# A change to a kernel

A Trainium2 kernel in raw Bass. Each change is traced through the code before it is run; then its result is given, and at the end why.

## The inputs

From the reference program:

~~~python
kernel_name = 'mk_seq_preln_d2_jaxref_r8_526a00'
~~~

The reference program's inputs, by name, type and shape:

~~~text
L0_attn_x: float32 [8, 256, 256]
L0_attn_weight_qkv: float32 [3072, 256]
L0_attn_weight_proj: float32 [256, 2048]
L0_ffn_weight: float32 [256, 256]
L0_ffn_bias: float32 [256]
L0_ffn_ln_gamma: float32 [256]
L0_ffn_ln_beta: float32 [256]
L1_attn_W_in: float32 [768, 256]
L1_attn_b_in: float32 [768]
L1_attn_W_out: float32 [256, 256]
L1_attn_b_out: float32 [256]
L1_ffn_wq_gate: int32 [704, 256]
L1_ffn_s_gate: float32 [704]
L1_ffn_wq_up: int32 [704, 256]
L1_ffn_s_up: float32 [704]
L1_ffn_wq_down: int32 [256, 704]
L1_ffn_s_down: float32 [256]
~~~

## The kernel

This version passes the check below. Parts that the changes do not touch are left out, as marked.

~~~python
from contextlib import ExitStack
import numpy as np
import concourse.bass as bass
from concourse import mybir
F32 = mybir.dt.float32
F32R = mybir.dt.float32r
I32 = mybir.dt.int32
ALU = mybir.AluOpType
ACT = mybir.ActivationFunctionType
AX = mybir.AxisListType
P = 128
NB = 8
S = 256
D = 256
KT = D // P
ST = S // P
NH = 16
NG = 4
DH = 128
J = NH // 2
HEADS_PER_GROUP = NH // NG
SCALE = float(1.0 / np.sqrt(np.float32(DH)))
EPS = 1e-5
MASKED = -3.0e38
HID = 704
ZERO_POINT = 128.0
HT = -(-HID // P)
HLAST = HID - (HT - 1) * P
CH = 1024
NRAW = 7
PASSES = ((0, 0), (0, 1), (1, 0))
def build(nc, x_in, wk_in, wv_in, wq_in, wp_in, wt_in, gb_in, bias_in, bin_in, win_in, wout_in, wgu_in, sgu_in,
          wd_in, rope_in, out):
    with ExitStack() as ctx:
        def sb(name, shape, dt=F32):
            return ctx.enter_context(nc.sbuf_tensor(name, shape, dt))
        def sem(name):
            return ctx.enter_context(nc.semaphore(name))
# ... lines 39 to 97 left out
        hidden = [rawf[:, 512 * (i + 1):512 * (i + 2)] for i in range(2)]
        scaled = (y, qkv[:, 0, 0, 0:2 * D].rearrange("p (t d) -> p t d", t=ST))
        biases = sb("biases", [P, 3, D])
        b_in = sb("b_in", [P, 3 * D])
# ... lines 102 to 118 left out
        bank = [ctx.enter_context(nc.psum_tensor(f"bank{i}", [P, 512], F32)) for i in range(8)]
# ... lines 120 to 128 left out
        s_st = sem("ln_stats")
        s_mo = sem("ln_moments")
        s_var = sem("ln_variance_plus_eps")
        s_rs = sem("ln_rstd")
# ... lines 133 to 178 left out
        s_fst = sem("ternary_ln_stats")
        s_fmo = sem("ternary_ln_moments")
        s_fvar = sem("ternary_ln_variances_joined")
        s_frs = sem("ternary_ln_rstd")
        s_fn = sem("ternary_xn_ready")
        s_fb = sem("ternary_bias_added")
        s_fT = sem("ternary_xT_in_psum")
        s_fz = sem("ternary_z_ready")
        s_fhi = sem("ternary_z_hi")
        s_flo = sem("ternary_z_lo")
        s_fp = sem("ternary_out_in_psum")
        s_fa = sem("ternary_added")
        s_ln = sem("linear_xn_ready")
        s_lres = sem("linear_residual_ready")
        s_lres1 = sem("linear_residual_half")
        s_lT = sem("linear_xT_in_psum")
        s_lhi = sem("linear_xT_hi")
        s_llo = sem("linear_xT_lo")
        s_lp = sem("linear_qkv_in_psum")
        s_le = sem("linear_qkv_ready")
        s_lc = sem("rope_cosine_products")
        s_lv = sem("linear_v_ready")
        s_bhi = sem("v_bias_hi")
        s_blo = sem("v_bias_split")
        s_lr1 = sem("rope_sine_products")
        s_lrs = sem("linear_residual_scale")
        s_lr = sem("rope_done")
        s_lsq = sem("k_norm_squared")
        s_lkb = sem("k_norm_bounded")
        s_lki = sem("k_inv_ready")
        s_lkv = sem("kv_ready")
        s_lA = sem("A_in_psum")
        s_lY = sem("linear_y_ready")
        s_lyT = sem("linear_yT_in_psum")
        s_lyhi = sem("linear_yT_hi")
        s_lylo = sem("linear_yT_lo")
        s_lo = sem("linear_out_in_psum")
        s_la = sem("linear_added")
        s_gn = sem("gated_xn_ready")
        s_gT = sem("gated_xT_in_psum")
        s_ghi = sem("gated_xT_hi")
        s_glo = sem("gated_xT_lo")
        s_gg = sem("gate_in_psum")
        s_gu_ = sem("up_in_psum")
        s_gs = sem("gate_ready")
        s_gh = sem("hidden_ready")
        s_ghh = sem("hidden_hi")
        s_ghl = sem("hidden_lo")
        s_gd = sem("down_in_psum")
        s_gsc = sem("down_scaled")
        s_ga = sem("gated_added")
        s_carrier = sem("wait_carrier")
        s_out = sem("out_stored")
        x_v = x_in.rearrange("b (t p) d -> b p t d", p=P)
        out_v = out.rearrange("b (t p) d -> b p t d", p=P)
        EARLY = ["k", ("q", 0), "v", ("q", 1)]
        LATE = [("p", 0), ("q", 2), ("p", 1), ("q", 3), ("p", 2), ("p", 3)]
        CHUNKS = EARLY[:3] + LATE[:1] + EARLY[3:] + LATE[1:]
        def chunk_parts(c):
            if c == "k":
                return wk_in, [big[:, a * CH:(a + 1) * CH] for a in range(2)]
            if c == "v":
                return wv_in, [big[:, (2 + a) * CH:(3 + a) * CH] for a in range(2)]
            if c[0] == "q":
                at = 4 + 2 * c[1]
                return wq_in[c[1]], [big[:, (at + a) * CH:(at + 1 + a) * CH] for a in range(2)]
            return wp_in[c[1]], [wp[:, c[1], a].rearrange("p h n -> p (h n)") for a in range(2)]
        def piece(src, room, first, last, rows=P):
            return src[0:rows, first:last], [part[0:rows, first:last] for part in room], rows
        in_room = [big[:, a * 1536:(a + 1) * 1536] for a in range(2)]
        gu_room = [big[:, 3072 + a * 4 * HID:3072 + (a + 1) * 4 * HID] for a in range(2)]
        out_room = [w1[:, (2 + 2 * a) * D:(4 + 2 * a) * D] for a in range(2)]
        down_room = [down[:, a].rearrange("p i n -> p (i n)") for a in range(2)]
        LAYER_WEIGHTS = [
            piece(raw_in, in_room, 0, 768), piece(raw_in, in_room, 768, 1536),
            piece(raw_gu, gu_room, 0, 2 * HID), piece(raw_gu, gu_room, 2 * HID, 4 * HID),
            piece(raw_out, out_room, 0, 512),
            piece(raw_d, down_room, 0, (HT - 1) * D), piece(raw_d, down_room, (HT - 1) * D, HT * D, HLAST),
        ]
        IN0, IN1, GU0, GU1, OUT, DOWN0, DOWN1 = range(7)
        LANDED = {IN0: (0, 16), IN1: (0, 16), OUT: (1, 16), GU0: (2, 16), GU1: (2, 16), DOWN0: (3, 32), DOWN1: (3, 32)}
        INTS = (GU0, GU1, DOWN0, DOWN1)
        def wait_apart(eng, semaphore, value):
            eng.wait_ge(semaphore, value)
            if not isinstance(value, int):
                eng.sem_inc(s_carrier, 1)
        def ahead(n, j, steps):
            return (n, j + steps) if j + steps < J else (n + 1, j + steps - J)
        def ternary_bank(n):
            return bO if isinstance(n, int) and n == NB - 1 else bM
        def v_bank(n, t):
            return ((bQ, bM) if isinstance(n, int) and n == 0 else (bT0, bT1))[t][:, 0:D]
        def z_of(n):
            return z_parts[isinstance(n, int) and n == NB - 1]
        def f32(ap):
            return ap.bitcast(F32)
        block = ctx.enter_context(nc.Block())
        @block.sync
        def _(sp):
            sp.dma_start(x[:, 0:ST, :], x_v[0]).then_inc(s_x[0], 16)
            for n, c in enumerate(CHUNKS):
                if n >= NRAW:
                    old = CHUNKS[n - NRAW]
                    sp.wait_ge(*((s_wsplit, EARLY.index(old) + 1) if old in EARLY else (s_wpool, LATE.index(old) + 1)))
                sp.dma_start(raw[:, n % NRAW, :], chunk_parts(c)[0]).then_inc(s_raw[n], 16)
                if n == 3:
                    sp.dma_start(x[:, ST:2 * ST, :], x_v[1]).then_inc(s_x[1], 16)
            sp.dma_start(raw_t, wt_in).then_inc(s_rawt, 16)
            for b in range(2, NB):
                sp.dma_start(x[:, ST * b:ST * (b + 1), :], x_v[b]).then_inc(s_x[b], 16)
            for dst, src in ((biases, bias_in), (b_in, bin_in), (gamma_beta, gb_in), (s_gu, sgu_in), (rope, rope_in)):
                sp.dma_start(dst[:], src).then_inc(s_tab, 16)
            sp.wait_ge(s_wsplit, len(EARLY))
            sp.wait_ge(s_wpool, len(LATE))
            sp.dma_start(raw_in, win_in).then_inc(s_rawl[0], 16)
            sp.dma_start(raw_out, wout_in).then_inc(s_rawl[1], 16)
            sp.dma_start(raw_gu.bitcast(I32), wgu_in).then_inc(s_rawl[2], 16)
            wd = raw_d.bitcast(I32).rearrange("p (i n) -> p i n", i=HT)
            sp.dma_start(wd[:, 0:HT - 1, :], wd_in[0:(HT - 1) * P, :].rearrange("(i p) n -> p i n", p=P)).then_inc(s_rawl[3], 16)
            sp.dma_start(wd[0:HLAST, HT - 1, :], wd_in[(HT - 1) * P:HID, :]).then_inc(s_rawl[3], 16)
            for b in range(NB):
                sp.wait_ge(s_ga, b + 3)
                sp.dma_start(out_v[b], x[:, ST * b:ST * (b + 1), :]).then_inc(s_out, 16)
            sp.wait_ge(s_out, 16 * NB)
        @block.gpsimd
        def _(pool):
            pool.memset(ident[:], 0.0).then_inc(s_const, 1)
            pool.memset(mask[:], 0.0).then_inc(s_const, 1)
            pool.memset(exponent[:, :], -0.5)
            pool.memset(ones[:, :], 1.0)
            pool.memset(lo_sums[:, :], 0.0)
            pool.wait_ge(s_const, 2)
            pool.affine_select(out=ident[:], in_=ident[:], compare_op=ALU.not_equal, fill=1.0, base=0,
                               pattern=[[-1, P]], channel_multiplier=1).then_inc(s_const, 1)
            pool.affine_select(out=mask[:, P:2 * P], in_=mask[:, P:2 * P], compare_op=ALU.is_ge, fill=MASKED,
                               base=0, pattern=[[-1, P]], channel_multiplier=1).then_inc(s_const, 1)
            def inv_std(call):
                wait_apart(pool, s_mo, call + 1)
                pool.tensor_scalar(variance[:, :], moments[:, :, 1], EPS, None, ALU.add).then_inc(s_var, 1)
                pool.wait_ge(s_var, call + 1)
                pool.tensor_tensor(rstd[:, :], variance[:, :], exponent[:, 0:ST], ALU.pow).then_inc(s_rs, 1)
            def inv_std_twice(n):
                wait_apart(pool, s_fvar, n + 1)
                pool.tensor_tensor(t_rstd[:, :], t_variance[:, :], exponent[:, 0:ST], ALU.pow).then_inc(s_frs, 1)
            def add_row(n, row):
                xs = x[:, bass.ds(ST * n, ST), :]
                return pool.tensor_tensor(xs, xs, biases[:, row:row + 1, :].to_broadcast([P, ST, D]), ALU.add)
            def ternary_bias(n):
                wait_apart(pool, s_fn, n + 1)
                add_row(n, 0).then_inc(s_fb, 1)
            def rotate(n, q, t):
                u = ST * n + t
                qk = qkv[:, q, t, 0:2 * D].rearrange("p (c d) -> p c d", c=2)[:, :, 0:P]
                pairs = qk.rearrange("p c (i e) -> p c i e", e=2)
                sin = rope[:, 1, t].rearrange("p c (i e) -> p c i e", e=2)
                turned = rot2[:, t].rearrange("p c (i e) -> p c i e", e=2)
                wait_apart(pool, s_le, u + 1)
                for e in range(2):
                    m = pool.tensor_tensor(turned[:, :, :, e], pairs[:, :, :, 1 - e], sin[:, :, :, e], ALU.mult)
                m.then_inc(s_lr1, 1)
                wait_apart(pool, s_lr1, u + 1)
                wait_apart(pool, s_lc, u + 1)
                pool.tensor_tensor(qk, rot1[:, t], rot2[:, t], ALU.add).then_inc(s_lr, 1)
            def k_inverse(n):
                wait_apart(pool, s_lsq, n + 1)
                pool.tensor_scalar(k_bound[:, :], k_norm[:, :], 1e-24, None, ALU.max).then_inc(s_lkb, 1)
                pool.wait_ge(s_lkb, n + 1)
                pool.tensor_tensor(k_inv[:, :], k_bound[:, :], exponent[:, 0:ST], ALU.pow).then_inc(s_lki, 1)
            def linear_bias(n):
                wait_apart(pool, s_lres1, n + 1)
                add_row(n, 1).then_inc(s_lres, 1)
            def normalise(n, j):
                wait_apart(pool, s_ri, J * n + j + 1)
                for r, (a, b) in enumerate(((0, P), (P, 3 * P))):
                    m = pool.tensor_scalar(prob[:, j % 2, 0, a:b], prob[:, j % 2, 0, a:b], rowinv[:, j % 2, r:r + 1], None, ALU.mult)
                m.then_inc(s_pn0, 1)
            def late_lo(i):
                n = CHUNKS.index(LATE[i])
                hi, lo = chunk_parts(LATE[i])[1]
                pool.wait_ge(s_raw[n], 16)
                pool.wait_ge(s_wph, i + 1)
                pool.tensor_tensor(lo, raw[:, n % NRAW, :], f32(hi), ALU.subtract).then_inc(s_wpool, 1)
            def gated_weights_lo(n, count):
                src, (high, low), _ = LAYER_WEIGHTS[n]
                pool.wait_ge(s_lwhi, n + 1)
                m = pool.tensor_tensor(low, src, f32(high), ALU.subtract)
                if count:
                    m.then_inc(s_gwlo, 1)
# ... lines 367 to 380 left out
                        linear_bias(0)
                        gated_weights_lo(GU0, False)
                    if j == 6 and last:
                        gated_weights_lo(GU1, True)
                        linear_bias(1)
                    if isinstance(n, int) and n == 0 and j + 2 < len(LATE):
                        late_lo(j + 2)
            inv_std(0)
            late_lo(0)
            normalise(0, 0)
            late_lo(1)
            normalise(0, 1)
            batch(0, False)
            pool.wait_ge(s_tab, 16 * 5)
            with pool.Fori(1, NB - 1) as n:
                batch(n, False)
            batch(NB - 1, True)
            def linear(n, q, last):
                rotate(n, q, 0)
                inv_std(NB + 2 + n)
                rotate(n, q, 1)
                if isinstance(n, int) and n == 1:
                    ternary_bias(NB - 1)
                k_inverse(n)
                if not last:
                    linear_bias(n + 2)
            linear(0, 0, False)
            inv_std_twice(NB - 1)
            linear(1, 1, False)
            with pool.Fori(1, NB // 2 - 1) as m:
                for q in range(2):
                    linear(2 * m + q, q, False)
            for q in range(2):
                linear(NB - 2 + q, q, True)
            def finish(b, q):
                xs = x[:, bass.ds(ST * b, ST), :]
                wait_apart(pool, s_gsc, b + 1)
                pool.tensor_tensor(xs, xs, scaled[q][:, :, :], ALU.add).then_inc(s_ga, 1)
            pool.sem_inc(s_ga, 2)
            def gated(m, first, last):
                if not last:
                    inv_std(2 * NB + 2 * m + 2)
                if not first:
                    for q in range(2):
                        finish(2 * m - 2 + q, q)
                if not last:
                    inv_std(2 * NB + 2 * m + 3)
            gated(0, True, False)
            with pool.Fori(1, NB // 2 - 1) as m:
                gated(m, False, False)
            gated(NB // 2 - 1, False, True)
            for q in range(2):
                finish(NB - 2 + q, q)
        def mm3(pe, out, lhs, rhs, first, last, passes=PASSES):
            for i, (a, b) in enumerate(passes):
                m = pe.matmul(out, lhs(a), rhs(b), start=first and i == 0, stop=last and i == len(passes) - 1,
                              skip_group_check=True)
            return m
        @block.tensor
        def _(pe):
            def transposes(out, src):
                for k in range(KT):
                    for t in range(ST):
                        m = pe.transpose(out[:, k * S + t * P:k * S + (t + 1) * P], src[:, t, k * P:(k + 1) * P], ident[:])
                return m
            def x_transpose(n):
                pe.wait_ge(s_xn, n + 1)
                if not (isinstance(n, int) and n == 0):
                    pe.wait_ge(*((s_half, 1) if isinstance(n, int) and n == 1 else (s_fa, n - 1)))
                transposes(bM, xn).then_inc(s_xTp, 1)
            def k_project(n, half):
                if half == 0:
                    pe.wait_ge(s_xlo, n + 1)
                else:
                    pe.wait_ge(s_klo, 2 * n + 1)
                for i in range(2):
                    g = 2 * half + i
                    for k in range(KT):
                        m = mm3(pe, bM[:, i * S:(i + 1) * S], lambda a: wk[:, a, k, g * DH:(g + 1) * DH],
                                lambda a: xT[:, a, k, :], k == 0, k == KT - 1)
                m.then_inc(s_kp, 1)
            def v_project(n, t):
                if t == 0:
                    pe.wait_ge(s_klo, 2 * n + 2)
                else:
                    pe.wait_ge(s_vlo, 2 * n + 1)
                for k in range(KT):
                    m = mm3(pe, bM[:, :], lambda a: xT[:, a, k, t * P:(t + 1) * P], lambda a: wv[:, a, k, :],
                            k == 0, k == KT - 1)
                m.then_inc(s_vp, 1)
            def q_project(n, j):
                if not (isinstance(n, int) and n == 0 and j == 0):
                    pe.wait_ge(s_qlo, J * n + j)
                for i in range(2):
                    h = 2 * j + i
                    for k in range(KT):
                        m = mm3(pe, bQ[:, i * S:(i + 1) * S],
                                lambda a: wq[:, h // 4, a, k, (h % 4) * DH:(h % 4 + 1) * DH],
                                lambda a: xT[:, a, k, :], k == 0, k == KT - 1)
                m.then_inc(s_qp, 1)
            def scores(n, j):
                t, g = J * n + j, 2 * j // HEADS_PER_GROUP
                pe.wait_ge(s_qlo, t + 1)
                pe.wait_ge(s_klo, 2 * n + 1 + g // 2)
# ... lines 485 to 532 left out
            def weights(n, early=0, late=0):
                if isinstance(n, int) and n == 0:
                    if early:
                        pe.wait_ge(s_wsplit, early)
                    if late:
                        pe.wait_ge(s_wpool, late)
            def batch(n, last):
                for j in range(J):
# ... lines 541 to 545 left out
                    if isinstance(n, int) and n == 0:
                        if j == 2:
                            pe.wait_ge(s_vlo, 2)
                            pe.wait_ge(s_abs, 1)
                            pe.matmul(bM[:, 0:1], ones[:, :], abs_sum[:, 0:1], start=True, stop=True).then_inc(s_absp, 1)
                    elif j == 3:
                        ternary(n - 1, bM)
                    if j in (5, 6) and not last:
# ... lines 554 to 560 left out
                    if j == 4:
                        linear_transpose(0) if last else x_transpose(n + 1)
                    attend(n, j)
                    if j >= 6 and last:
# ... lines 565 to 568 left out
                if not last:
                    v_project(n + 1, 0)
                else:
                    linear_transpose(1)
                out_project(n, J - 1)
            def ternary_transpose(n):
                pe.wait_ge(s_fn, n + 1)
                transposes(ternary_bank(n), txn).then_inc(s_fT, 1)
# ... lines 577 to 587 left out
            def linear_transpose(n):
                pe.wait_ge(s_ln, n + 1)
                if isinstance(n, int) and n == 0:
                    pe.wait_ge(s_fa, NB - 1)
                else:
                    pe.wait_ge(s_llo, n)
                if isinstance(n, int) and n == 1:
                    pe.wait_ge(s_lv, ST)
                transposes(bM, xn).then_inc(s_lT, 1)
            def linear_qkv(n, q, t):
                pe.wait_ge(s_llo, n + 1)
                if isinstance(n, int) and n == 0:
                    pe.wait_ge(s_blo, 1)
                    pe.wait_ge(s_lwlo, 2)
                    pe.wait_ge(s_mx, 2 * J * NB)
                    pe.wait_ge(s_qlo, J * NB)
                else:
                    pe.wait_ge(s_le, ST * n - ST + t + 1)
                    pe.wait_ge(s_lv, ST * n - ST + t + 1)
                for out, a0, a1 in ((bQK[t][:, :], 0, 2 * D), (v_bank(n, t), 2 * D, 3 * D)):
                    for k in range(KT):
                        m = mm3(pe, out, lambda a: xTs[q][:, a, k, t * P:(t + 1) * P], lambda a: lin_w[:, a, k, a0:a1],
                                k == 0, k == KT - 1 and a0 == 0)
                for a in range(2):
                    m = pe.matmul(v_bank(n, t), mean_rows, v_bias[:, a, :], start=False, stop=a == 1, skip_group_check=True)
                m.then_inc(s_lp, 1)
            def linear_sum(n):
                pe.wait_ge(s_lkv, n + 1)
                if not (isinstance(n, int) and n == 0):
                    pe.wait_ge(s_lY, n)
                for t in range(ST):
                    m = pe.matmul(bQ[:, 0:D], ones[:, :], kv[:, t, :], start=t == 0, stop=t == ST - 1)
                m.then_inc(s_lA, 1)
            def linear_y_transpose(n):
                pe.wait_ge(s_lY, n + 1)
                if not (isinstance(n, int) and n == 0):
                    pe.wait_ge(s_lylo, n)
                transposes(bO, y).then_inc(s_lyT, 1)
            def linear_out(n):
                pe.wait_ge(s_lylo, n + 1)
                if isinstance(n, int) and n == 0:
                    pe.wait_ge(s_lwlo, 3)
                    pe.wait_ge(s_fa, NB)
                else:
                    pe.wait_ge(s_la, n)
                for t in range(ST):
# ... lines 634 to 637 left out
            def linear(n, q, qkv_on=True, sum_on=True, out_on=True, next_on=True, weight_parts=2):
                if qkv_on:
                    linear_qkv(n, q, 0)
                if isinstance(n, int) and n == 2:
                    ternary(NB - 1, bY)
                if out_on:
                    linear_y_transpose(n - 2)
                if next_on:
                    linear_transpose(n + 1)
                elif n <= NB:
                    gated_transpose(n - NB + 1)
                if qkv_on:
                    linear_qkv(n, q, 1)
                if sum_on:
                    linear_sum(n - 1)
                if isinstance(n, int) and n == 1:
                    pe.wait_ge(s_olo, J * NB)
                    ternary_transpose(NB - 1)
                if isinstance(n, int) and n > NB:
                    gate_and_up(0, 1, weight_parts)
                if out_on:
                    linear_out(n - 2)
                if isinstance(n, int) and n == NB:
                    gate_and_up(0, 0, weight_parts)
            bG, bU, bD = (bS0, bS1), (bT0, bT1), (bQ, bO)
            def gated_transpose(b):
                pe.wait_ge(s_gn, b + 1)
                if isinstance(b, int) and b == 0:
                    pe.wait_ge(s_flag, 1)
                else:
                    pe.wait_ge(s_glo, b)
                transposes(bM, xn).then_inc(s_gT, 1)
            def gate_and_up(m, i, weight_parts):
                u = HT * m + i
                rows = P if i < HT - 1 else HLAST
                if i == 0:
                    pe.wait_ge(s_glo, 2 * m + 2)
# ... lines 675 to 685 left out
            def down_project(m, i, weight_parts):
                u = HT * m + i
                rows = P if i < HT - 1 else HLAST
                pe.wait_ge(s_ghl, u + 1)
                if i == 0:
                    if isinstance(m, int) and m == 0:
                        pe.wait_ge(s_dwlo, 1)
                        pe.wait_ge(s_lylo, NB)
                    else:
                        pe.wait_ge(s_gsc, 2 * m)
                for b in range(2):
                    for t in range(ST):
                        at = b * S + t * P
                        mm = mm3(pe, bD[b][:, t * D:(t + 1) * D], lambda a: hT[i % 3][0:rows, a, at:at + P],
                                 lambda a: down[0:rows, a, i, :], i == 0 and t == 0, i == HT - 1,
                                 PASSES if weight_parts == 2 else PASSES[::2])
                    if i == HT - 1:
                        mm.then_inc(s_gd, 1)
            def gated(m, first, last, weight_parts):
                for i in range(HT):
                    if not (first and i < 2):
                        gate_and_up(m, i, weight_parts)
                    if i > 1:
                        down_project(m, i - 2, weight_parts)
                    elif not first:
                        down_project(m - 1, HT - 2 + i, weight_parts)
                    if i in (2, 4) and not last:
                        gated_transpose(2 * m + 1 + i // 2)
            def keep_busy(count):
                for _ in range(count):
                    pe.transpose(bY[:, 0:P], ident[:], ident[:])
# ... lines 717 to 745 left out
            def rest(weight_parts):
                linear(NB, 0, qkv_on=False, next_on=False, weight_parts=weight_parts)
                linear(NB + 1, 1, qkv_on=False, sum_on=False, next_on=False, weight_parts=weight_parts)
                gated(0, True, False, weight_parts)
                with pe.Fori(1, NB // 2 - 1) as m:
                    gated(m, False, False, weight_parts)
                gated(NB // 2 - 1, False, True, weight_parts)
                for i in (HT - 2, HT - 1):
                    down_project(NB // 2 - 1, i, weight_parts)
# ... lines 755 to 761 left out
        def _(act):
            def hi(out, src, waits, done):
                act.wait_ge(*waits)
                act.activation(out, src, ACT.Copy).then_inc(done, 1)
            def early(i):
                n = CHUNKS.index(EARLY[i])
                act.wait_ge(s_raw[n], 16)
                act.activation(chunk_parts(EARLY[i])[1][0], raw[:, n % NRAW, :], ACT.Copy).then_inc(s_whi, 1)
            def late_hi(i):
                n = CHUNKS.index(LATE[i])
                act.wait_ge(s_raw[n], 16)
                act.activation(chunk_parts(LATE[i])[1][0], raw[:, n % NRAW, :], ACT.Copy).then_inc(s_wph, 1)
            def x_hi(n):
                hi(xT[:, 0].rearrange("p k s -> p (k s)"), bM[:, :], (s_xTp, n + 1), s_xhi)
            def k_hi(n, half):
                hi(kT[:, 0, 2 * half:2 * half + 2].rearrange("p g s -> p (g s)"), bM[:, :], (s_kp, 2 * n + half + 1), s_khi)
            def v_hi(n, t):
                hi(v[:, 0, t], bM[:, :], (s_vp, 2 * n + t + 1), s_vhi)
            def q_hi(n, j):
                hi(qT[:, 0].rearrange("p h s -> p (h s)"), bQ[:, :], (s_qp, J * n + j + 1), s_qhi)
            def pT_hi(n, j):
                t = J * n + j
                hi(pT0[:, 0], bT0[:, :], (s_pTp, 2 * t + 1), s_pThi)
                hi(pT1[:, 0], bT1[:, 0:2 * P], (s_pTp, 2 * t + 2), s_pThi)
            def o_hi(n, j):
                hi(oT[:, j % 2, 0], bO[:, :], (s_op, J * n + j + 1), s_ohi)
            def exps(n, j):
                t = J * n + j
                act.wait_ge(s_nm, t + 1)
                for i in range(2):
                    for r, (a, b) in enumerate(((0, P), (P, 3 * P))):
                        m = act.activation(prob[:, j % 2, i, a:b], prob[:, j % 2, i, a:b], ACT.Exp, scale=SCALE,
                                           bias=negmax[:, 2 * i + r:2 * i + r + 1],
                                           accum_out=rowsum[:, 2 * i + r:2 * i + r + 1])
                m.then_inc(s_ex, 1)
            def batch(n, last):
                for j in range(J):
# ... lines 799 to 812 left out
                    if j == 4:
                        linear_x_hi(0, 0) if last else x_hi(n + 1)
                    if last:
                        if j in (0, 3):
                            subtract_zero_point(GU0 if j == 0 else GU1)
                        if j in (1, 2):
                            if j == 1:
                                act.wait_ge(s_vp, 2 * NB)
                            late_layer_hi(IN0 if j == 1 else IN1)
                        if j == 4:
                            act.wait_ge(s_qp, J * NB - 2)
# ... lines 824 to 844 left out
            def late_layer_hi(n):
                src, (high, _), _ = LAYER_WEIGHTS[n]
                if n in (GU0, GU1):
                    act.wait_ge(s_zero, INTS.index(n) + 1)
                else:
                    act.wait_ge(s_rawl[LANDED[n][0]], LANDED[n][1])
                if n in (DOWN0, DOWN1):
                    act.activation(high, src.bitcast(I32), ACT.Copy, bias=-ZERO_POINT).then_inc(s_lwhi, 1)
                else:
                    act.activation(high, src, ACT.Copy).then_inc(s_lwhi, 1)
            def sum_lo(n):
                src, (_, low), rows = LAYER_WEIGHTS[n]
                i = INTS.index(n)
                act.activation(src, f32(low), ACT.Abs, accum_out=lo_sums[0:rows, i:i + 1]).then_inc(s_los, 1)
            def subtract_zero_point(n):
                src = LAYER_WEIGHTS[n][0]
                act.wait_ge(s_rawl[LANDED[n][0]], LANDED[n][1])
                act.activation(src, src.bitcast(I32), ACT.Copy, bias=-ZERO_POINT).then_inc(s_zero, 1)
# ... lines 863 to 871 left out
            def linear_x_hi(n, q):
                hi(xTs[q][:, 0].rearrange("p k s -> p (k s)"), bM[:, :], (s_lT, n + 1), s_lhi)
            def gated_x_hi(b, m=0, q=None):
                q = b if q is None else q
                act.wait_ge(s_gT, b + 1)
                act.activation(xT4[:, m, 0, :, q * S:(q + 1) * S], bM[:, :].rearrange("p (k s) -> p k s", k=KT),
                               ACT.Copy).then_inc(s_ghi, 1)
            def linear_residual(n):
                act.wait_ge(s_lrs, n + 1)
                for t in range(ST):
                    xs = x[:, bass.ds(ST * n + t, 1), :].rearrange("p o d -> p (o d)")
                    m = act.activation(xs, xs, ACT.Identity, bias=residual_scale[:, 1, t:t + 1],
                                       scale=residual_scale[:, 0, t:t + 1])
                m.then_inc(s_lres1, 1)
            def linear_squares(n, q):
                act.wait_ge(s_lr, ST * n + ST)
                for t in range(ST):
                    m = act.activation(k_square[:, t, :], qkv[:, q, t, D:2 * D], ACT.Square, accum_out=k_norm[:, t:t + 1])
                m.then_inc(s_lsq, 1)
            def linear_v(n, q, t):
                act.wait_ge(s_lp, ST * n + t + 1)
                if t == 0 and not (isinstance(n, int) and n < 2):
                    act.wait_ge(s_lkv, n - 1)
                act.activation(qkv[:, q, t, 2 * D:3 * D], v_bank(n, t), ACT.Copy).then_inc(s_lv, 1)
            def linear(n, q, qkv_on=True, out_on=True, next_on=True, norm_on=True):
                if qkv_on:
                    linear_v(n, q, 0)
                if out_on:
                    hi(yT[:, 0].rearrange("p k s -> p (k s)"), bO[:, :], (s_lyT, n - 1), s_lyhi)
                if next_on:
                    linear_x_hi(n + 1, 1 - q)
                elif n <= NB:
                    gated_x_hi(n - NB + 1)
                if qkv_on:
                    linear_v(n, q, 1)
                if isinstance(n, int) and n == 1:
                    act.wait_ge(s_gwlo, 1)
                    sum_lo(GU0)
                    sum_lo(GU1)
                    ternary_hi(NB - 1)
                if isinstance(n, int) and n == NB - 2:
                    act.wait_ge(s_dwlo, 1)
                    sum_lo(DOWN0)
                    sum_lo(DOWN1)
                if qkv_on:
                    linear_squares(n, q)
                if norm_on:
                    linear_residual(n + 2)
            bG = (bS0, bS1)
            def gated_tile(m, i):
                u = HT * m + i
                rows = P if i < HT - 1 else HLAST
                act.wait_ge(s_gg, u + 1)
                if not (isinstance(m, int) and m == 0 and i == 0):
# ... lines 926 to 929 left out
            def gated(m, first, last):
                for i in range(HT):
                    if not (first and i == 0):
                        gated_tile(m, i)
                    if i in (2, 4) and not last:
                        gated_x_hi(2 * m + 1 + i // 2, m + 1, i // 2 - 1)
# ... lines 936 to 961 left out
            with act.Fori(1, NB // 2 - 1) as m:
                for q in range(2):
                    linear(2 * m + q, q)
            linear(NB - 2, 0, norm_on=False)
            linear(NB - 1, 1, next_on=False, norm_on=False)
            linear(NB, 0, qkv_on=False, next_on=False, norm_on=False)
            gated_tile(0, 0)
            linear(NB + 1, 1, qkv_on=False, next_on=False, norm_on=False)
            gated(0, True, False)
            with act.Fori(1, NB // 2 - 1) as m:
# ... lines 972 to 974 left out
        def _(dve):
            def x_tile(b, t):
                return x[:, bass.ds(ST * b + t, 1), :].rearrange("p o d -> p (o d)")
            def ln_moments(call, b):
                for t in range(ST):
                    m = dve.bn_stats(stats[:, t, :], x_tile(b, t))
                m.then_inc(s_st, 1)
                wait_apart(dve, s_st, call + 1)
                for t in range(ST):
                    m = dve.bn_aggr(moments[:, t, :], stats[:, t, :])
                m.then_inc(s_mo, 1)
            def ln_apply(call, b):
                dve.wait_ge(s_mo, call + 1)
                dve.wait_ge(s_rs, call + 1)
                for t in range(ST):
                    m = dve.tensor_scalar(xn[:, t, :], x_tile(b, t), moments[:, t, 0:1], rstd[:, t:t + 1],
                                          ALU.subtract, ALU.mult)
                return m
            def lo(out, src, hi, waits, done):
                dve.wait_ge(*waits)
                dve.tensor_tensor(out, src, f32(hi), ALU.subtract).then_inc(done, 1)
            def early(i):
                n = CHUNKS.index(EARLY[i])
                hi, low = chunk_parts(EARLY[i])[1]
                dve.wait_ge(s_raw[n], 16)
                lo(low, raw[:, n % NRAW, :], hi, (s_whi, i + 1), s_wsplit)
            def x_apply(n):
                if not (isinstance(n, int) and n == 0):
                    dve.wait_ge(s_xTp, n)
                ln_apply(n, n).then_inc(s_xn, 1)
            def x_lo(n):
                lo(xT[:, 1].rearrange("p k s -> p (k s)"), bM[:, :], xT[:, 0].rearrange("p k s -> p (k s)"),
                   (s_xhi, n + 1), s_xlo)
            def k_lo(n, half):
                part = [kT[:, a, 2 * half:2 * half + 2].rearrange("p g s -> p (g s)") for a in range(2)]
                lo(part[1], bM[:, :], part[0], (s_khi, 2 * n + half + 1), s_klo)
            def v_lo(n, t):
                lo(v[:, 1, t], bM[:, :], v[:, 0, t], (s_vhi, 2 * n + t + 1), s_vlo)
            def q_lo(n, j):
                part = [qT[:, a].rearrange("p h s -> p (h s)") for a in range(2)]
                lo(part[1], bQ[:, :], part[0], (s_qhi, J * n + j + 1), s_qlo)
            def pT_lo(n, j, part):
                pT, src = ((pT0, bT0[:, :]), (pT1, bT1[:, 0:2 * P]))[part]
                lo(pT[:, 1], src, pT[:, 0], (s_pThi, 2 * (J * n + j) + part + 1), s_pTlo)
            def o_lo(n, j):
                lo(oT[:, j % 2, 1], bO[:, :], oT[:, j % 2, 0], (s_ohi, J * n + j + 1), s_olo)
            def row_max(n, j):
# ... lines 1022 to 1024 left out
                diagonal = mask[:, P:2 * P].rearrange("p (o n) -> p o n", o=1).to_broadcast([P, 2, P])
                dve.tensor_tensor(prob[:, j % 2, :, 0:P], halves[:, :, 0], diagonal, ALU.add).then_inc(s_sc, 1)
                def sum_and_max(i, r, src, other):
                    a, b = ((0, P), (P, 3 * P))[r]
                    return dve.tensor_tensor_reduce(prob[:, j % 2, i, a:b], src, other, 1.0, MASKED,
                                                    ALU.add, ALU.max, rowmax[:, 2 * i + r:2 * i + r + 1])
                wait_apart(dve, s_sp, 2 * t + 2)
                for i in range(2):
# ... lines 1033 to 1049 left out
            def add_y(n):
                dve.wait_ge(s_yp, n + 1)
                xs = x[:, bass.ds(ST * n, ST), :].rearrange("p t d -> p (t d)")
                dve.tensor_tensor(xs, bY[:, :], xs, ALU.add).then_inc(s_ya, 1)
            def batch(n, last):
                for j in range(J):
# ... lines 1056 to 1072 left out
                    if j == 4:
                        linear_x_lo(0, 0) if last else x_lo(n + 1)
                    if j == 0 and not (isinstance(n, int) and n == 0):
                        ternary_moments(n - 1)
                    if j == 2 and not last:
                        if isinstance(n, int):
                            dve.wait_ge(s_x[n + 1], 16)
                        ln_moments(n + 1, n + 1)
                    if j == 3 and not last:
                        x_apply(n + 1)
                    if isinstance(n, int) and n == 0 and j >= 3:
                        ternary_weights(j - 3)
                    if last:
                        if j == 2:
                            ln_moments(NB, 0)
                        if j == 3:
                            linear_apply(0)
                        if j == 4:
                            late_layer_lo(IN0)
                        if j == 5:
                            dve.wait_ge(s_lrs, 1)
                            ln_moments(NB + 1, 1)
                            late_layer_lo(IN1)
                        if j == 6:
# ... lines 1097 to 1111 left out
            def ternary_weights(part):
                if part == 0:
                    dve.wait_ge(s_absp, 1)
                    dve.tensor_scalar(scale_eps[:, :], bM[:, 0:1], 1.0 / (D * D), EPS, ALU.mult, ALU.add).then_inc(s_half, 1)
                    dve.wait_ge(s_half, 1)
                    dve.tensor_scalar(half_scale[:, 0:1], scale_eps[:, :], 0.5, None, ALU.mult)
# ... lines 1118 to 1128 left out
            def late_layer_lo(n):
                src, (high, low), _ = LAYER_WEIGHTS[n]
                lo(low, src, high, (s_lwhi, n + 1), s_lwlo)
            def ternary_moments(n):
# ... lines 1133 to 1140 left out
                dve.wait_ge(s_fmo, n + 1)
                dve.tensor_scalar(t_variance[:, :], t_moments[:, :, 1], 1.0 + EPS, EPS * EPS, ALU.mult, ALU.add).then_inc(s_fvar, 1)
            def ternary_apply(n):
                dve.wait_ge(s_frs, n + 1)
                for t in range(ST):
                    m = dve.tensor_scalar(txn[:, t, :], x_tile(n, t), t_moments[:, t, 0:1], t_rstd[:, t:t + 1],
                                          ALU.subtract, ALU.mult)
                m.then_inc(s_fn, 1)
            def ternary_lo(n):
                lo(zT[:, 1].rearrange("p k s -> p (k s)"), z_of(n), zT[:, 0].rearrange("p k s -> p (k s)"), (s_fhi, n + 1), s_flo)
            def add_bank(n, out_bank, out_ready, residual_ready, done):
                dve.wait_ge(out_ready, n + 1)
                dve.wait_ge(residual_ready, n + 1)
                xs = x[:, bass.ds(ST * n, ST), :].rearrange("p t d -> p (t d)")
                dve.tensor_tensor(xs, out_bank[:, :], xs, ALU.add).then_inc(done, 1)
            def linear_apply(n):
                if isinstance(n, int) and n == 0:
                    dve.wait_ge(s_xTp, NB)
                else:
                    dve.wait_ge(s_lT, n)
                    dve.wait_ge(s_lres1, n)
                ln_apply(NB + n, n).then_inc(s_ln, 1)
                dve.tensor_scalar(residual_scale[:, 0, :], rstd[:, :], 1.0, None, ALU.add)
                dve.scalar_tensor_tensor(residual_scale[:, 1, :], moments[:, :, 0], -1.0, rstd[:, :], ALU.mult,
                                         ALU.mult).then_inc(s_lrs, 1)
            def linear_x_lo(n, q):
                lo(xTs[q][:, 1].rearrange("p k s -> p (k s)"), bM[:, :], xTs[q][:, 0].rearrange("p k s -> p (k s)"), (s_lhi, n + 1), s_llo)
            def linear_qkv(n, q, t):
                dve.wait_ge(s_lp, ST * n + t + 1)
                if t == 0 and not (isinstance(n, int) and n < 2):
                    dve.wait_ge(s_lY, n - 1)
                u = ST * n + t
                dve.tensor_tensor(qkv[:, q, t, 0:2 * D], bQK[t][:, :], b_in[:, 0:2 * D], ALU.add).then_inc(s_le, 1)
                dve.wait_ge(s_le, u + 1)
                if not (isinstance(n, int) and n == 0):
                    dve.wait_ge(s_lr, u - 1)
                qk = qkv[:, q, t, 0:2 * D].rearrange("p (c d) -> p c d", c=2)[:, :, 0:P]
                dve.tensor_tensor(rot1[:, t], qk, rope[:, 0, t], ALU.mult).then_inc(s_lc, 1)
            def linear_kv(n, q):
                dve.wait_ge(s_lki, n + 1)
                if not (isinstance(n, int) and n == 0):
                    dve.wait_ge(s_lA, n)
                for t in range(ST):
                    m = dve.scalar_tensor_tensor(kv[:, t, :], qkv[:, q, t, D:2 * D], k_inv[:, t:t + 1],
                                                 qkv[:, q, t, 2 * D:3 * D], ALU.mult, ALU.mult)
                m.then_inc(s_lkv, 1)
            def linear_y(n, q):
                dve.wait_ge(s_lA, n + 1)
                if isinstance(n, int) and n == 0:
                    dve.wait_ge(s_fT, NB)
                for t in range(ST):
                    m = dve.tensor_tensor(y[:, t, :], bQ[:, 0:D], qkv[:, q, t, 0:D], ALU.mult)
                m.then_inc(s_lY, 1)
            def linear(n, q, qkv_on=True, sum_on=True, out_on=True, next_on=True, norm_on=True):
                if qkv_on:
                    linear_qkv(n, q, 0)
                if norm_on:
                    ln_moments(NB + 2 + n, n + 2)
                elif n < NB:
                    ln_moments(NB + 2 + n, n + 2 - NB)
                if sum_on:
                    linear_kv(n - 1, 1 - q)
                if out_on:
                    part = [yT[:, a].rearrange("p k s -> p (k s)") for a in range(2)]
                    lo(part[1], bO[:, :], part[0], (s_lyhi, n - 1), s_lylo)
                if next_on:
                    linear_x_lo(n + 1, 1 - q)
                elif n <= NB:
                    gated_x_lo(n - NB + 1)
                if qkv_on:
                    linear_qkv(n, q, 1)
                if isinstance(n, int) and n == 1:
                    ternary_apply(NB - 1)
                if sum_on and not (isinstance(n, int) and n == 1):
                    linear_y(n - 1, 1 - q)
                if norm_on:
                    linear_apply(n + 2)
                elif n < NB:
                    gated_apply(n + 2 - NB)
                if isinstance(n, int) and n == 1:
                    linear_y(0, 0)
                if isinstance(n, int) and n > NB:
                    hidden_tile(0, 1)
                    hidden_lo(0, 0)
                if out_on:
                    add_bank(n - 2, bY, s_lo, s_lres, s_la)
            def gated_apply(b):
                if isinstance(b, int) and b == 0:
                    dve.wait_ge(s_lT, NB)
                else:
                    dve.wait_ge(s_gT, b)
                ln_apply(2 * NB + b, b).then_inc(s_gn, 1)
            def gated_x_lo(b, m=0, q=None):
                q = b if q is None else q
                dve.wait_ge(s_ghi, b + 1)
                dve.tensor_tensor(xT4[:, m, 1, :, q * S:(q + 1) * S], bM[:, :].rearrange("p (k s) -> p k s", k=KT),
                                  f32(xT4[:, m, 0, :, q * S:(q + 1) * S]), ALU.subtract).then_inc(s_glo, 1)
            def hidden_tile(m, i):
                u = HT * m + i
                rows = P if i < HT - 1 else HLAST
                dve.wait_ge(s_gu_, u + 1)
                dve.wait_ge(s_gs, u + 1)
                if not (isinstance(m, int) and m == 0 and i < 2):
                    dve.wait_ge(s_ghl, u - 1)
                dve.scalar_tensor_tensor(hidden[i % 2][0:rows, :], bU[i % 2][0:rows, :], s_gu[0:rows, 1, i:i + 1],
                                         gate[0:rows, :], ALU.mult, ALU.mult).then_inc(s_gh, 1)
            def hidden_lo(m, i):
                rows = P if i < HT - 1 else HLAST
                dve.wait_ge(s_ghh, HT * m + i + 1)
                dve.tensor_tensor(hT[i % 3][0:rows, 1], hidden[i % 2][0:rows, :], f32(hT[i % 3][0:rows, 0]),
                                  ALU.subtract).then_inc(s_ghl, 1)
            def scale_down(b, q):
                dve.wait_ge(s_gd, b + 1)
                dve.wait_ge(s_ga, b + 1)
                for t in range(ST):
                    m = dve.tensor_tensor(scaled[q][:, t, :], bD[q][:, t * D:(t + 1) * D], biases[:, 2, :], ALU.mult)
                m.then_inc(s_gsc, 1)
            def gated(m, first, last):
                for i in range(HT):
                    if not (first and i < 2):
                        hidden_tile(m, i)
                    if i == 1 and not first:
                        for q in range(2):
                            scale_down(2 * m - 2 + q, q)
                    if i == 3 and not last:
                        gated_x_lo(2 * m + 2, m + 1, 0)
                    if i > 0:
                        if not (first and i == 1):
                            hidden_lo(m, i - 1)
                    elif not first:
                        hidden_lo(m - 1, HT - 1)
                    if not last:
                        if i == 4:
                            gated_x_lo(2 * m + 3, m + 1, 1)
                        if i in (1, 3):
                            gated_apply(2 * m + 2 + i // 2)
                        if i == 2:
                            dve.wait_ge(s_gn, 2 * m + 3)
                        if i in (0, 2):
                            ln_moments(2 * NB + 2 * m + 2 + i // 2, 2 * m + 2 + i // 2)
            bQK, bU, bD = (bS0, bS1), (bT0, bT1), (bQ, bO)
            dve.wait_ge(s_const, 4)
            dve.wait_ge(s_x[0], 16)
            ln_moments(0, 0)
            x_apply(0)
            early(0)
# ... lines 1287 to 1289 left out
            q_lo(0, 0)
            early(2)
            k_lo(0, 1)
            row_max(0, 0)
            q_lo(0, 1)
            early(3)
            normalise(0, 0)
            row_max(0, 1)
            q_lo(0, 2)
            normalise(0, 1)
            v_lo(0, 0)
            batch(0, False)
            dve.wait_ge(s_tab, 16 * 5)
            for b in range(2, NB):
                dve.wait_ge(s_x[b], 16)
            with dve.Fori(1, NB - 1) as n:
                batch(n, False)
            batch(NB - 1, True)
            dve.wait_ge(s_lrs, 2)
            ln_moments(NB + 2, 2)
            linear_qkv(0, 0, 1)
            linear_x_lo(1, 1)
            add_y(NB - 1)
            ternary_moments(NB - 1)
            linear_apply(2)
            linear(1, 1, out_on=False)
            ternary_lo(NB - 1)
            for n in (DOWN0, DOWN1):
                src, (high, low), _ = LAYER_WEIGHTS[n]
                dve.wait_ge(s_lwhi, n + 1)
                m = dve.scalar_tensor_tensor(low, src.bitcast(I32), -ZERO_POINT, f32(high), ALU.add, ALU.subtract)
            m.then_inc(s_dwlo, 1)
            add_bank(NB - 1, bY, s_fp, s_fb, s_fa)
            with dve.Fori(1, NB // 2 - 1) as m:
                for q in range(2):
                    linear(2 * m + q, q)
            linear(NB - 2, 0, norm_on=False)
            dve.wait_ge(s_lop, 1)
            dve.tensor_reduce(lo_sum[:, :], bM[:, 0:4], AX.X, ALU.add).then_inc(s_lor, 1)
            dve.wait_ge(s_lor, 1)
            dve.tensor_scalar(lo_flag[:, :], lo_sum[:, :], 0.0, None, ALU.is_gt).then_inc(s_flag, 1)
            linear(NB - 1, 1, norm_on=False, next_on=False)
            linear(NB, 0, qkv_on=False, next_on=False, norm_on=False)
            hidden_tile(0, 0)
            linear(NB + 1, 1, qkv_on=False, sum_on=False, next_on=False, norm_on=False)
            gated(0, True, False)
            with dve.Fori(1, NB // 2 - 1) as m:
                gated(m, False, False)
            gated(NB // 2 - 1, False, True)
            hidden_lo(NB // 2 - 1, HT - 1)
            for q in range(2):
                scale_down(NB - 2 + q, q)
def kernel(**inputs):
    import concourse.bacc as bacc
    from concourse.bass_utils import run_bass_kernel_spmd
    def tiles(w):
        return w.reshape(-1, P, w.shape[1]).transpose(1, 0, 2)
    def rows(*vectors):
        return np.ascontiguousarray(np.stack([np.broadcast_to(r, (P, r.shape[-1])) for r in vectors], 1))
    w = {k: np.asarray(a) for k, a in inputs.items()}
    qkv = w["L0_attn_weight_qkv"].reshape(NG, HEADS_PER_GROUP + 2, DH, D)
    proj = w["L0_attn_weight_proj"].T.reshape(4, 4, DH, D)
    last = {k: w[k].T for k in ("L1_ffn_wq_gate", "L1_ffn_wq_up", "L1_ffn_wq_down")}
    inv_freq = np.float32(1.0) / np.float32(10000.0) ** (np.arange(0, P, 2, dtype=np.float32) / np.float32(P))
    angle = np.repeat(np.arange(S, dtype=np.float32)[:, None] * inv_freq[None, :], 2, axis=1).reshape(ST, P, P)
    sign = np.where(np.arange(P) % 2 == 0, np.float32(-1.0), np.float32(1.0))
    rope = np.stack([np.cos(angle), np.sin(angle) * sign]).astype(np.float32)
    hid = np.zeros((2, HT * P), np.float32)
    hid[0, :HID], hid[1, :HID] = w["L1_ffn_s_gate"], w["L1_ffn_s_up"]
    arrays = {
        "x": w["L0_attn_x"],
        "wk": tiles(qkv[:, HEADS_PER_GROUP].reshape(NG * DH, D).T),
        "wv": tiles(qkv[:, HEADS_PER_GROUP + 1].reshape(NG * DH, D).T),
        "wq": np.stack([tiles(qkv[g, :HEADS_PER_GROUP].reshape(-1, D).T) for g in range(NG)]),
        "wp": proj.transpose(0, 2, 1, 3),
        "wt": tiles(w["L0_ffn_weight"].T),
        "gamma_beta": np.stack([w["L0_ffn_ln_gamma"].reshape(KT, P), w["L0_ffn_ln_beta"].reshape(KT, P)]).transpose(2, 0, 1),
        "biases": rows(w["L0_ffn_bias"], w["L1_attn_b_out"], w["L1_ffn_s_down"]),
        "b_in": rows(w["L1_attn_b_in"]),
        "w_in": tiles(w["L1_attn_W_in"].T),
        "w_out": tiles(w["L1_attn_W_out"].T),
        "w_gu": np.stack([tiles(last["L1_ffn_wq_gate"]), tiles(last["L1_ffn_wq_up"])], 1),
        "s_gu": hid.reshape(2, HT, P).transpose(2, 0, 1),
        "w_down": last["L1_ffn_wq_down"],
        "rope": np.repeat(rope.transpose(2, 0, 1, 3)[:, :, :, None], 2, axis=3),
    }
    flat = {"wk", "wv", "wt", "w_in", "w_out", "w_gu", "b_in"}
    nc = bacc.Bacc("TRN2", target_bir_lowering=False, num_devices=1)
    aps = []
    for name, a in arrays.items():
        if name in flat:
            a = a.reshape(P, -1)
        if name in ("wq", "wp"):
            a = a.reshape(4, P, -1)
        arrays[name] = a = np.ascontiguousarray(a)
        aps.append(nc.dram_tensor("in_" + name, a.shape, mybir.dt.from_np(a.dtype), kind="ExternalInput").ap())
    out = nc.dram_tensor("out", (NB, S, D), F32, kind="ExternalOutput").ap()
    build(nc, *aps, out)
    return run_bass_kernel_spmd(nc, [{"in_" + k: a for k, a in arrays.items()}], core_ids=[0]).results[0]["out"]
~~~

## The check

Each version is built for the chip and then run in the instruction-level simulator with its race detector on. The run must end, and the outputs must be finite and agree with the reference within bounds. A version can fail by a data race, a semaphore race, a deadlock, NaN or inf, wrong values, a read of memory that it has not written, or a refusal by the build. The simulator fills memory that was never written with NaN and refuses most reads of bytes that still belong to an earlier tile.

## Change 1, to the kernel above

~~~diff
--- before.py
+++ after.py
@@ -227,6 +227,7 @@
         s_gd = sem("down_in_psum")
         s_gsc = sem("down_scaled")
         s_ga = sem("gated_added")
+        s_gl = sem("gated_last_pair_added")
         s_carrier = sem("wait_carrier")
         s_out = sem("out_stored")
         x_v = x_in.rearrange("b (t p) d -> b p t d", p=P)
@@ -297,7 +298,7 @@
             sp.dma_start(wd[:, 0:HT - 1, :], wd_in[0:(HT - 1) * P, :].rearrange("(i p) n -> p i n", p=P)).then_inc(s_rawl[3], 16)
             sp.dma_start(wd[0:HLAST, HT - 1, :], wd_in[(HT - 1) * P:HID, :]).then_inc(s_rawl[3], 16)
             for b in range(NB):
-                sp.wait_ge(s_ga, b + 3)
+                sp.wait_ge(*((s_ga, b + 3) if b < NB - 2 else (s_gl, b - NB + 3)))
                 sp.dma_start(out_v[b], x[:, ST * b:ST * (b + 1), :]).then_inc(s_out, 16)
             sp.wait_ge(s_out, 16 * NB)
         @block.gpsimd
@@ -429,8 +430,6 @@
             with pool.Fori(1, NB // 2 - 1) as m:
                 gated(m, False, False)
             gated(NB // 2 - 1, False, True)
-            for q in range(2):
-                finish(NB - 2 + q, q)
         def mm3(pe, out, lhs, rhs, first, last, passes=PASSES):
             for i, (a, b) in enumerate(passes):
                 m = pe.matmul(out, lhs(a), rhs(b), start=first and i == 0, stop=last and i == len(passes) - 1,
@@ -1194,15 +1193,15 @@
             def linear(n, q, qkv_on=True, sum_on=True, out_on=True, next_on=True, norm_on=True):
                 if qkv_on:
                     linear_qkv(n, q, 0)
-                if norm_on:
-                    ln_moments(NB + 2 + n, n + 2)
-                elif n < NB:
-                    ln_moments(NB + 2 + n, n + 2 - NB)
                 if sum_on:
                     linear_kv(n - 1, 1 - q)
                 if out_on:
                     part = [yT[:, a].rearrange("p k s -> p (k s)") for a in range(2)]
                     lo(part[1], bO[:, :], part[0], (s_lyhi, n - 1), s_lylo)
+                if norm_on:
+                    ln_moments(NB + 2 + n, n + 2)
+                elif n < NB:
+                    ln_moments(NB + 2 + n, n + 2 - NB)
                 if next_on:
                     linear_x_lo(n + 1, 1 - q)
                 elif n <= NB:
@@ -1338,7 +1337,11 @@
             gated(NB // 2 - 1, False, True)
             hidden_lo(NB // 2 - 1, HT - 1)
             for q in range(2):
-                scale_down(NB - 2 + q, q)
+                b = NB - 2 + q
+                scale_down(b, q)
+                dve.wait_ge(s_gsc, b + 1)
+                xs = x[:, ST * b:ST * (b + 1), :]
+                dve.tensor_tensor(xs, xs, scaled[q][:, :, :], ALU.add).then_inc(s_gl, 1)
 def kernel(**inputs):
     import concourse.bacc as bacc
     from concourse.bass_utils import run_bass_kernel_spmd
~~~

### Trace

1. The hunks in order.
 - A new semaphore `s_gl` is allocated.
 - The SP store loop waits on `s_gl` instead of `s_ga` for b = 6, 7.
 - Pool loses `finish(6, 0)` and `finish(7, 1)`, with their `s_gsc` waits and their `s_ga` increments.
 - In the DVE `linear`, `ln_moments` (writes `stats`, `moments`; counts `s_st`, `s_mo`) moves behind `linear_kv` and the `yT` low part.
 - The DVE tail adds `scaled[q]` into x tiles 12..15 and increments `s_gl`.

2. `s_gl` is touched by one producer, DVE, and one waiter, SP. For b=6 the wait is 6-8+3 = 1, for b=7 it is 2. DVE increments it once for b=6 and once for b=7, in that order. Value 1 can only mean tile pair 6 and value 2 both. One more semaphore is a small growth; the total cannot be formed from the printed part.

3. Does `s_ga` still reach every printed wait? `pool.sem_inc(s_ga, 2)` gives 2. `gated(m)` with m=1, 2, 3 runs `finish(2 * m - 2 + q, q)`, so b = 0..5, and the end value is 8. SP waits b+3 for b ≤ 5, at most 8. `scale_down` waits b+1, at most 8 for b=7. The last wait is met exactly, with nothing spare and nothing missing.

4. Can `scale_down(6, 0)` overwrite `scaled[0]` (that is `y`) while Pool still reads it for b=4? It waits `s_ga` ≥ 7 = 2 + five finishes, so `finish(4)` has completed. `scale_down(7, 1)` waits 8, so `finish(5)` is done with `scaled[1]`. Both values are unchanged.

5. The new add reads what `scale_down` just wrote on the same engine. The Trainium skill's VectorE page warns that the drain does not make a same-engine read-after-write safe and that a semaphore does. `dve.wait_ge(s_gsc, b + 1)` stands between them. `s_gsc` has one increment per `scale_down`, on the last of its two writes: 7 after b=6, 8 after b=7. No earlier increment can satisfy it.

6. Operands of the add: `x[:, 12:14, :]` and `scaled[0]` are [128, 2, 256] fp32 in SBUF; `scaled[1]` is the `qkv` view rearranged to the same shape. Output equals the first input element for element. DVE may read and write SBUF, and b is a Python integer here.

7. Who else touches x pairs 6 and 7? Their last writer is `add_bank` in `linear(8)` and `linear(9)` on DVE. Later `ln_moments` and `ln_apply` read them. The apply's `s_gn` feeds the PE transpose, whose results lead through `s_glo`, gate, hidden and down to `s_gd`, on which `scale_down` waits. So writers and readers precede the add. The store waits for `s_gl`, incremented by the add itself. While pair 6 is stored, pair 7 is written: disjoint bytes.

8. The moved `ln_moments`: does delaying it close a cycle? Pool `linear(n)` blocks in `inv_std(NB + 2 + n)`. DVE now first needs `s_lki` ≥ n for `linear_kv(n-1)`; that comes from `k_inverse(n-1)`, in Pool's previous `linear`, before the block. Its input `s_lsq` ≥ n needs `s_lr` ≥ 2n, also from that previous call. `s_lA` ≥ n-1 comes from PE `linear(n-1)`.

9. The `yT` low part waits `s_lyhi` ≥ n-1. ACT's `hi` needs `s_lyT` ≥ n-1, from `linear_y_transpose(n-2)`, which needs `s_lY` ≥ n-1 from DVE `linear(n-1)`. Before it ACT does `linear_v(n, q, 0)`, needing `s_lp` and `s_lkv` ≥ n-1, both already possible. ACT's preceding `linear_residual(n+1)` needs `s_lrs` from the preceding DVE call. None needs the new moments.

10. Trips: n=1 has `out_on=False` and only needs `s_lki` ≥ 1, from Pool `linear(0)`, whose statistics call 10 was issued in the DVE prologue. n=4 follows steps 8 and 9 as written. n=7 computes call 17 on pair 1; `gated_apply(1)` comes after it and waits `s_gT` ≥ 1, from a transpose fed by `gated_apply(0)` of n=6. n=8 and 9 make no moments.

11. Data of the move: `stats` and `moments` are overwritten later than before, after the previous apply, whose `s_rs` wait shows Pool had read `moments`. `linear_apply(n + 2)` still follows and waits `s_mo` and `s_rs`. x pair n+2 is rewritten by ACT only after `s_lrs`, so the later read is still first. `linear_kv` and `lo` touch neither buffer, and keep their own waits; call order, hence the counts, is unchanged.

12. Lines of `gated_tile`, `gate_and_up` and `linear_out` are left out; no printed wait asks `s_ga` for more than 8. The riskiest new access is the DVE read of `scaled[q]` right after its write, closed by `dve.wait_ge(s_gsc, b + 1)`. No fault follows from the printed lines, so the forecast is a pass.

Verdict before the run: it passes the check (chance of passing: 90 in 100).

### Result

The version passed the check.

## Why change 1 passed

A near version failed with a semaphore race:

~~~text
SemaphoreRace: DVE (I-6118) increments semaphore 226:gated_added from 8 to 9 and is not ordered after SP (I-97)'s wait for it >= 8, which can be met by Pool (I-556) (incremented it to 8) and also by this update: on hardware the wait may pass after either.
~~~

From that version to this one:

~~~diff
--- before.py
+++ after.py
@@ -228,4 +228,5 @@
         s_gsc = sem("down_scaled")
         s_ga = sem("gated_added")
+        s_gl = sem("gated_last_pair_added")
         s_carrier = sem("wait_carrier")
         s_out = sem("out_stored")
@@ -298,5 +299,5 @@
             sp.dma_start(wd[0:HLAST, HT - 1, :], wd_in[(HT - 1) * P:HID, :]).then_inc(s_rawl[3], 16)
             for b in range(NB):
-                sp.wait_ge(s_ga, b + 3)
+                sp.wait_ge(*((s_ga, b + 3) if b < NB - 2 else (s_gl, b - NB + 3)))
                 sp.dma_start(out_v[b], x[:, ST * b:ST * (b + 1), :]).then_inc(s_out, 16)
             sp.wait_ge(s_out, 16 * NB)
@@ -1341,5 +1342,5 @@
                 dve.wait_ge(s_gsc, b + 1)
                 xs = x[:, ST * b:ST * (b + 1), :]
-                dve.tensor_tensor(xs, xs, scaled[q][:, :, :], ALU.add).then_inc(s_ga, 1)
+                dve.tensor_tensor(xs, xs, scaled[q][:, :, :], ALU.add).then_inc(s_gl, 1)
 def kernel(**inputs):
     import concourse.bacc as bacc
~~~

The fragile place is the SP wait for pair 5, `s_ga` >= 8. Pool's `gated` calls bring `s_ga` to 2 + 6 = 8, the last increment coming from `finish(5, 1)`.

Before the DVE add for pair 6, `scale_down(6, 0)` waits only for `s_ga` >= 7, which is `finish(4)`. Nothing there orders that add after `finish(5)`.

In the near version the add incremented `s_ga`. The message names this: DVE (I-6118) takes it from 8 to 9, unordered after SP (I-97)'s wait for 8, which Pool (I-556) can also meet. On hardware the DVE increment could arrive first, and SP could store pair 5 before Pool's add had finished. Likely, `scale_down(7, 1)`'s wait for 8 could then also pass early, while Pool still reads `scaled[1]` (not run on its own).

Here the add ends in `.then_inc(s_gl, 1)`, and SP waits `(s_gl, b - NB + 3)`, which is 1 and 2. `s_ga` keeps Pool as its only producer and `s_gl` has only DVE, so each value names one add. The rule comes from the message: a wait must not be reachable, in place of an increment it counted, by an increment from another engine that is ordered neither after the wait nor after the increments the wait counted. `dve.wait_ge(s_gsc, b + 1)` separately covers the same-engine read after write.

The trace in hindsight. Steps 2 and 3 decided it: one producer for `s_gl`, and `s_ga` ending at 8 from Pool alone. Step 4 holds the other needed fact, that `scale_down(6, 0)` waits only for 7, though the trace did not link it to the hazard of sharing `s_ga`. The recounts hold: 2 + 5 = 7 and 2 + 6 = 8 for `s_ga`, 7 and 8 for `s_gsc`, calls 10 and 17 for the statistics. The pass settles in the simulator that the moved `ln_moments` closes no cycle, and that the left-out lines named in step 12 need no further `s_ga` count. It settles nothing about the chip.

To carry over. When the last trips of a job move to another engine, check whether its increments can meet a wait meant for the old engine's earlier increment; for compute increments, a separate semaphore per engine keeps each value tied to one event.
